# A change to a kernel

A Trainium2 kernel in raw Bass. Each change is traced through the code before it is run; then its result is given, and at the end why.

## The inputs

From the reference program:

~~~python
kernel_name = 'mk_xattn_ffn_d2_seqx_r8_412e62'
~~~

The reference program's inputs, by name, type and shape:

~~~text
x: float32 [8, 128, 256]
ctx_2048: float32 [8, 128, 256]
L0_xattn_encoding: float32 [2, 1, 1, 256, 8]
L0_xattn_Wq: float32 [128, 128]
L0_xattn_bq: float32 [128]
L0_xattn_Wk: float32 [128, 128]
L0_xattn_bk: float32 [128]
L0_xattn_Wv: float32 [128, 128]
L0_xattn_bv: float32 [128]
L0_xattn_Wm: float32 [128, 128]
L0_xattn_bm: float32 [128]
L0_ffn_router_weight: float32 [16, 256]
L0_ffn_e_bias: float32 [16]
L0_ffn_w_up: float32 [16, 256, 128]
L0_ffn_w_down: float32 [16, 128, 256]
L0_ffn_shared_up: float32 [256, 512]
L0_ffn_shared_down: float32 [512, 256]
L1_xattn_Wq: float32 [256, 256]
L1_xattn_Wk: float32 [256, 256]
L1_xattn_Wv: float32 [256, 256]
L1_ffn_W: float32 [256, 256]
L1_ffn_bias: float32 [256]
L1_ffn_rw1: float32 [64, 256]
L1_ffn_rb1: float32 [64]
L1_ffn_rw2: float32 [32, 64]
L1_ffn_rb2: float32 [32]
L1_ffn_A: float32 [16, 16, 256]
L1_ffn_B: float32 [16, 256, 16]
L1_ffn_gates: float32 [16]
~~~

## The kernel

This version passes the check below. Parts that the changes do not touch are left out, as marked.

~~~python
import itertools
import math
from contextlib import ExitStack
import numpy as np
import concourse.bass as bass
from concourse import mybir
F32 = mybir.dt.float32
BF16 = mybir.dt.bfloat16
I32 = mybir.dt.int32
ALU = mybir.AluOpType
ACT = mybir.ActivationFunctionType
AX_X = mybir.AxisListType.X
P = 128
NB = 8
# ... lines 15 to 18 left out
SCALE = HD ** -0.5
TERMS = 6
ROWS = 64
# ... lines 22 to 27 left out
INTER = 128
SHARED = 512
NCH = NE + SHARED // INTER
TOK = NB * P
HALF = TOK // 2
RH = 64
# ... lines 34 to 47 left out
    def then(self, ins):
        self.n += 1
        ins.then_inc(self.sem, 1)
        self.eng.wait_ge(self.sem, self.base + self.n)
# ... lines 52 to 56 left out
def build(nc, t, out):
    with ExitStack() as ctx:
# ... lines 59 to 111 left out
        before = sb("before", [P, P], BF16)
# ... lines 113 to 152 left out
        nrb1 = sb("nrb1", [2 * RH, 2])
        eh = sb("eh", [2 * RH, HALF // 2])
# ... lines 155 to 168 left out
        misc_free = sem("misc_free")
# ... lines 170 to 279 left out
        def tile_w(n, t_):
            at = 2 * (n % 2) + t_
            return f32_of(qstk[0])[:, at * D:(at + 1) * D]
# ... lines 283 to 291 left out
        def gather_buf(b, k):
            at = (2 * b + k) * D + (2 * b + k >= NB) * (NCH - NE) * INTER
            return wup.rearrange("p f e i -> p (f e i)")[:, at:at + D]
# ... lines 295 to 336 left out
                    A_AT[use_] = A_END
                    A_END += banks_of(use_)
        def first_use(start, uses, steps, flags, b):
            if isinstance(b, int):
                return start + sum(count(uses, steps, flags, x) for x in range(b))
            per = count(uses, steps, flags, 1)
            return start + count(uses, steps, flags, 0) - per + per * b
        CHUNK = NCH // 4
        FFN_IN = 16 * (2 * 4 + 2)
        B_EARLY = 6
        N_SHARED = NCH - NE
        SHARED_OF = ((0, 4), (4, 2), (6, 2))
        B_END = A_END
        C_PRO = [("v", 0), ("xT", 0), ("q", 0), ("xT", 1), ("q", 1), ("qT", 0), ("qT", 1)]
        C_GONE = [("v", 0), ("xT", 0), ("xT", 1), ("q", 0), ("qT", 0), ("q", 1), ("qT", 1)]
        C_BANK = {("v", 0): 4, ("xT", 0): 5, ("q", 0): 6, ("xT", 1): 0, ("q", 1): 1, ("qT", 0): 2, ("qT", 1): 2}
        def pro_bank(kind, b):
            return psum[:, C_BANK[kind, b], :]
        def pro_full(kind, b):
            return B_END + C_PRO.index((kind, b)) + 1
        def pro_gone(kind, b):
            return B_END + C_GONE.index((kind, b)) + 1
# ... lines 359 to 365 stand in the diff
                u += {1: [("xT", 2)], 3: [("q", 2)], 4: [("v", 1)], 6: [("qT", 2)]}.get(spot, [])
            u += [("qT", b + 2)] if spot == 3 and 0 < b < NB - 2 else []
            u += [("o", b - 1)] if spot == 4 and b else []
# ... lines 369 to 375 stand in the diff
        def bank_of(*use):
            return misc(C_FIRST + USES.index(use))
        def by_act(use):
            return use[0] in ("dxT", "wide", "v", "xT") and use != ("v", 1)
        def gone_v(*use):
            assert not by_act(use)
            return C_FIRST + len([x for x in USES[:USES.index(use) + 1] if not by_act(x)])
        def gone_a(*use):
            assert by_act(use)
            return len([x for x in USES[:USES.index(use) + 1] if by_act(x)])
        def wait_gone(engine, use):
            if by_act(use):
                engine.wait_ge(x_copied, gone_a(*use))
            else:
                engine.wait_ge(misc_free, gone_v(*use))
        def d_xn(b):
            return sq[:, (b % 2) * D:(b % 2 + 1) * D] if b % 4 >= 2 else xn[b % 2][:]
        N_RAW = 3
        def raw(b):
            return prob[2][:, b * 2 * D:(b + 1) * 2 * D] if b < 2 else f32_of(qstk[2])[:, 0:2 * D]
        def wide_bank(b):
            return bank_of("wide", 7) if b == 7 else psum[:, b - N_RAW, :]
# ... lines 398 to 406 stand in the diff
        def y_banks(c):
            return psum[:, 2:4, :] if c == 0 else psum[:, 7:8, :]
        def shared_rows(c):
            first, n = SHARED_OF[c]
            return slice(first * P, (first + n) * P)
        def shared_width(c):
            return SHARED_OF[c][1] * P
        def stack_rows(par, ten, half):
            return scr[par, ten].rearrange("(k r) n -> r k n", r=P)[:, 4 * half:4 * half + 4, :]
        def parts_count(b):
            return 96 * (b // SETS + 1) + 16 * (b % SETS == 0)
        def ones_of(eng, par):
            halves = vt[par][:].rearrange("m a (g t j) r -> m (a g) t j r", g=2, t=2)
            eng.memset(halves[:, :, 0, :, 24:25], 1.0)
            eng.memset(halves[:, :, 1, :, 17:18], 1.0).then_inc(pv_free, 1)
        def add_factors(eng):
            eng.tensor_tensor(qk[:], rope_ab[:, 0], rope_ab[:, 1], ALU.add).then_inc(qk_ready, 1)
        def take_rest(eng, par):
            eng.tensor_tensor(qk_rest[:], qk[:], parts[par][:, :, 0, :], ALU.subtract).then_inc(rest_done, 1)
        def take_third(eng, par, tens=slice(0, 2)):
            eng.tensor_tensor(parts[par][:, tens, 2, :], qk_rest[:, tens, :], parts[par][:, tens, 1, :], ALU.subtract
                              ).then_inc(lo_done, 1)
        block = ctx.enter_context(nc.Block())
        @block.sync
        def _(sp):
# ... lines 432 to 481 left out
            def max_rows(b, half, ready):
                sp.wait_ge(misc_free, ready)
# ... lines 484 to 512 left out
            for dst, name in ((wc[:], "wc"), (wd[:], "wd"), (wb[:], "wb"), (w1[:], "w1"), (w2[:], "w2"),
                              (nrb1[:, 0:1], "rb1")):
# ... lines 515 to 580 left out
        def _(pe):
# ... lines 582 to 592 left out
            def max_scores(par, pair, banks):
                for nb in range(2):
                    for s in range(2):
                        rows = slice(ROWS * s, ROWS * s + ROWS)
# ... lines 597 to 606 left out
            def scores(b, k, first=False):
# ... lines 608 to 611 left out
                for mb in range(2):
                    for s in range(2):
                        rows = slice(ROWS * s, ROWS * s + ROWS)
# ... lines 615 to 633 left out
            def turn_x(b):
                pe.wait_ge(xn_ready, NB + b + 1)
                if b < 2:
                    pe.wait_ge(misc_free, A_END)
# ... lines 638 to 646 left out
            for use in PROLOGUE[1:]:
                kind, b = use[0:2]
                u = PRO_AT[use]
                if u + banks_of(use) > 3:
                    pe.wait_ge(misc_free, u - 3 + banks_of(use))
# ... lines 652 to 668 left out
            def a_use(use, bank, u):
                kind, b = use[0:2]
                pe.wait_ge(misc_free, u - 3 + banks_of(use))
# ... lines 672 to 802 left out
            project_keys(3)
            up(0, 0)
            up(0, 1)
            experts = []
            for n in range(2 * N_SHARED):
                down(n // N_SHARED, n % N_SHARED)
                if n + 2 < 2 * N_SHARED:
                    up((n + 2) // N_SHARED, (n + 2) % N_SHARED)
                if n in (3, 4):
                    pe.wait_ge(owner_ready, 1)
                    experts.extend(counted(mybir.EngineType.PE, 16 * (n - 3), min(16 * (n - 2), TILES)))
            def products_wide(b, bank):
                pe.wait_ge(x_copied, gone_a("dxT", b))
                for f in range(2):
                    last = nc.tensor.matmul(bank, xnT[:, f, b * P:(b + 1) * P], wd[:, f, :], start=(f == 0), stop=(f == 1))
                return last
            def d_use(kind, n, bank):
                if kind == "dxT":
                    pe.wait_ge(xn_ready, 3 * NB + n + 1)
                    transposes([d_xn(n)[:, f * P:(f + 1) * P] for f in range(2)], bank)
                elif kind == "wide":
                    products_wide(n, bank).then_inc(misc_full, 1)
# ... lines 825 to 837 stand in the diff
                    last.then_inc(misc_full, 1)
            def wait_bank(use):
                i = USES.index(use)
                if i < 2:
                    pe.wait_ge(misc_free, C_FIRST + i - 1)
                else:
                    wait_gone(pe, USES[i - 2])
            def c_use(kind, b, bank):
                if kind == "xT":
                    pe.wait_ge(xn_ready, 2 * NB + b + 1)
                    transposes([xn[b % 2][:, f * P:(f + 1) * P] for f in range(2)], bank)
                elif kind == "q":
                    if b < 2:
                        pe.wait_ge(misc_free, pro_gone("xT", b))
                    else:
                        wait_gone(pe, ("xT", b))
                    for f in range(2):
                        last = nc.tensor.matmul(bank[:, 0:D], xT1[:, f, :], wc[:, f, 0:D], start=(f == 0), stop=(f == 1))
                    last.then_inc(misc_full, 1)
                elif kind == "qT":
                    transposes([qkn[:, 0, f * P:(f + 1) * P] for f in range(2)], bank)
                elif kind == "v":
# ... lines 860 to 866 left out
            def scores_c(b, k):
# ... lines 868 to 874 left out
                if b == 0 and k < 2:
                    pe.wait_ge(stacked_a, k + 1)
                    pe.wait_ge(misc_free, pro_gone("q", 1) if k == 0 else pro_gone("qT", 1))
                if b == 0 and k % 2:
                    pe.wait_ge(stacked_v, k // 2 + 1)
                for pp in range(2):
                    for ch in range(2):
                        for s in range(2):
                            at, rows = 2 * pp + ch, slice(ROWS * s, ROWS * s + ROWS)
                            last = nc.tensor.matmul(exp_buf(k)[:, s, at * P:(at + 1) * P],
# ... lines 885 to 888 left out
            def pv_c(b, par, k):
# ... lines 890 to 893 left out
                for pp in range(2):
                    for j in range(4):
                        h = 4 * pp + j
                        at = 4 * (j % 2) + 2 * pp + j // 2
                        g = 2 * (k % 2) + pp
                        last = nc.tensor.matmul(pv_bank(k // 2)[32 * j:32 * j + 32, g * P:(g + 1) * P],
                                                v[:, 8 * k + h, 8:40], prob[k % 2][:, at * P:(at + 1) * P],
# ... lines 901 to 952 left out
            def place_queries(part, made):
                pe.wait_ge(made, NB + 1)
                for g, kp in itertools.product(range(4), range(2)):
                    rows = slice(32 * g, 32 * g + 32)
# ... lines 957 to 970 left out
            pe.wait_ge(misc_free, pro_gone("q", 0))
# ... lines 972 to 978 left out
            pe.wait_ge(misc_free, pro_gone("q", 1))
# ... lines 980 to 982 left out
            def ring(*use):
                wait_bank(use)
                (d_use if use[0] in ("dxT", "wide", "dh", "dlg") else c_use)(*use, bank_of(*use))
            for b in range(NB):
                for spot in range(2 * C_STEPS):
                    step = spot // 2
                    if spot % 2:
                        pv_c(b, b % 2, step)
                    elif step < C_STEPS - 1:
                        scores_c(b, step + 1)
                    elif b + 1 < NB:
                        scores_c(b + 1, 0)
                    for use in c_uses(b, spot):
                        ring(*use)
            def wide(b):
                products_wide(b, wide_bank(b)).then_inc(wide_done, 1)
            def flip_wxa(b):
                if b >= 2:
                    pe.wait_ge(wt_done, b - 1)
                    pe.wait_ge(result, min(b - 1, N_RAW))
                pe.wait_ge(wxa_done, b + 1)
                for f in range(2):
                    last = nc.tensor.transpose(psum[:, 6 + b % 2, f * P:(f + 1) * P], wxa[b % 4][:, f * P:(f + 1) * P],
                                               eye[:])
                last.then_inc(wt_full, 1)
            def delta(b):
                pe.wait_ge(wt_done, b + 1)
                for f in range(2):
# ... lines 1011 to 1038 stand in the diff
                    flip_wxa(b + 1)
                delta(b)
        @block.scalar
        def _(act):
            def exps(b, k):
                act.wait_ge(st_full, b * PAIRS + k + 1)
                nc.scalar.activation(prob[(b * PAIRS + k) % 3][:], exp_buf(k).rearrange("p a n -> p (a n)"), ACT.Exp,
                                     scale=SCALE).then_inc(exp_done, 1)
            def first_parts(b):
                act.wait_ge(qk_ready, b + 2)
                if b >= 2:
                    act.wait_ge(parts_out[(b - 2) % SETS], parts_count(b - 2))
                nc.scalar.copy(parts[b % 2][:, :, 0, :], qk[:]).then_inc(hi_done, 1)
            def second_parts(b):
                act.wait_ge(rest_done, b + 1)
                nc.scalar.copy(parts[b % 2][:, :, 1, :], qk_rest[:]).then_inc(mid_done, 1)
            def take_values(b):
                u = A_AT["v+wm", b - 1]
                act.wait_ge(misc_full, u + 1)
                if b >= 2:
                    act.wait_ge(pv_done, QUADS * (b - 1))
                nc.scalar.copy(vt[b % 2][:, :, :, 8:16], misc(u)[:, 0:D].rearrange("m (a h d) -> m a h d", a=2, d=HD)
                               ).then_inc(v_taken, 1)
# ... lines 1062 to 1068 left out
            def up_weights(first):
                e = slice(first, first + CHUNK)
                act.dma_start(wup[:, :, e, :], t["wup"][:, :, e, :]).then_inc(ffn_in, 16)
            def down_weights(first):
                e = slice(first, first + CHUNK)
# ... lines 1074 to 1111 left out
            nc.scalar.activation(sc[:], sc[:], ACT.Exp, scale=-1.0).then_inc(sig_ready, 1)
# ... lines 1113 to 1145 left out
            for n in range(TILE_PAIRS):
                if n + 1 < TILE_PAIRS:
                    take_weights(n + 1)
                wide = len(tiles_of(n)) * P
                act.wait_ge(u_full, n + 1)
                nc.scalar.activation(rel[n % 2][:, 0:wide], psum[:, n % 2, 0:wide], ACT.Relu).then_inc(r_done, 1)
                act.wait_ge(r_done, n + 1)
                nc.scalar.activation(act2[n % 2][:, 0:wide], rel[n % 2][:, 0:wide], ACT.Square).then_inc(s_done, 1)
# ... lines 1154 to 1165 left out
            def guess_roots(b):
                act.wait_ge(ss_ready, b + 1)
                nc.scalar.activation(log_s[:], ss[b % 2][:], ACT.Ln, bias=eps_v[:, b:b + 1], scale=1.0
                                     ).then_inc(log_done, 1)
                act.wait_ge(log_done, 2 * b + 1)
                nc.scalar.activation(guess[b % 2][:, 0, :], log_s[:], ACT.Exp, bias=lead[:], scale=-0.5
# ... lines 1172 to 1181 left out
            def second_parts_c(gone, par):
                act.wait_ge(misc_free, gone)
                nc.scalar.copy(parts[par][:, 0, 1, :], qk_rest[:, 0, :]).then_inc(mid_done, 1)
            def take_xT_c(b):
                act.wait_ge(misc_full, full("xT", b))
                nc.scalar.copy(xT1[:], bank_of("xT", b)[:, 0:D].rearrange("p (f n) -> p f n", f=2)).then_inc(x_copied, 1)
            def take_v_c(b):
                act.wait_ge(misc_full, full("v", b))
                act.wait_ge(pv_done, NB * QUADS + (b - 1) * C_STEPS)
                nc.scalar.copy(vt[b % 2][:].rearrange("m a h r -> m (a h) r")[:, :, 8:16],
                               bank_of("v", b)[:, 0:D].rearrange("m (h d) -> m h d", d=HD)).then_inc(x_copied, 1)
            def stack_placed(g):
                act.wait_ge(placed, g + 1)
                nc.scalar.copy(qstk[0][:, 2 * g:2 * g + 2, :].rearrange("p k n -> p (k n)"), psum[:, 4 + g, :]
                               ).then_inc(stacked_a, 1)
            def pro_split(b):
                act.wait_ge(parts_out[b], parts_count(NB - 2 + b))
                first_parts_c(pro_full("qT", b), pro_bank("qT", b), b, None)
                second_parts_c(pro_gone("qT", b), b)
            squares(0, pro_full("q", 0), pro_bank("q", 0))
            guess_roots(0)
            squares(1, pro_full("q", 1), pro_bank("q", 1))
            pro_split(0)
            guess_roots(1)
            for g in (0, 2):
                stack_placed(g)
# ... lines 1208 to 1214 stand in the diff
                nc.scalar.copy(xnT[:, :, b * P:(b + 1) * P], bank_of("dxT", b)[:, 0:D].rearrange("p (f n) -> p f n", f=2)
                               ).then_inc(x_copied, 1)
            def take_wide(b):
                act.wait_ge(misc_full, full("wide", b))
                nc.scalar.copy(raw(b), bank_of("wide", b)).then_inc(x_copied, 1)
            def guess_ln(j, first, n):
                blocks = slice(first, first + n)
                act.wait_ge(ln_ready, j + 1)
                nc.scalar.activation(ln_log[:, blocks], ln_v[:, blocks], ACT.Ln).then_inc(ln_step, 1)
                act.wait_ge(ln_step, 3 * j + 1)
                nc.scalar.activation(ln_g[:, 0, blocks], ln_log[:, blocks], ACT.Exp, bias=lead[:], scale=-0.5
                                     ).then_inc(ln_step, 1)
                act.wait_ge(ln_step, 3 * j + 2)
                nc.scalar.activation(ln_g[:, 1, blocks], ln_g[:, 0, blocks], ACT.Square).then_inc(ln_step, 1)
            def gap_exp(c):
                act.wait_ge(gap_done, c + 1)
                nc.scalar.activation(top_i[:, 0:4], top_i[:, 0:4], ACT.Exp).then_inc(egap_done, 1)
            for b in range(NB):
                for k in range(C_STEPS):
                    act.wait_ge(st_full, NB * PAIRS + b * C_STEPS + k + 1)
                    nc.scalar.activation(prob[k % 2][:], exp_buf(k).rearrange("p a n -> p (a n)"), ACT.Exp,
                                         scale=SCALE).then_inc(exp_done, 1)
                    if k == 0:
                        if b == 1:
                            first_parts_c(full("qT", 2), bank_of("qT", 2), 0, 0)
                            second_parts_c(gone_v("qT", 2), 0)
                        if 0 < b < NB - 2:
                            squares(b + 2, full("q", b + 2), bank_of("q", b + 2))
                        if b == 6:
                            take_dxT(0)
                            take_dxT(1)
                        if b == 7:
                            guess_ln(1, 4, 2)
                    if k == 1:
                        if 0 < b < NB - 2:
                            guess_roots(b + 2)
                        if b + 1 < NB and by_act(("v", b + 1)):
                            take_v_c(b + 1)
                        if b == 6:
                            take_dxT(2)
                            take_dxT(3)
                        if b == 0 and by_act(("xT", 2)):
                            take_xT_c(2)
                    if k == 2:
                        if b == 0:
                            squares(2, full("q", 2), bank_of("q", 2))
                        if b == 5:
                            guess_ln(0, 0, 4)
                        if 0 < b < NB - 2:
# ... lines 1264 to 1272 stand in the diff
                        elif b < NB - 2:
                            second_parts_c(gone_v("qT", b + 2), b % 2)
                        if b + 3 < NB and by_act(("xT", b + 3)):
# ... lines 1276 to 1296 stand in the diff
            gap_exp(1)
            for b in range(2, NB):
                take_wxa(b)
        @block.gpsimd
        def _(pool):
            steps = Steps(pool, pool_step)
            def rotate(ready):
                pool.wait_ge(misc_free, ready)
                add_factors(nc.gpsimd)
            def rest(b, par):
                pool.wait_ge(hi_done, b + 1)
                take_rest(nc.gpsimd, par)
            def third(b, par):
                pool.wait_ge(mid_done, b + 1)
                take_third(nc.gpsimd, par)
            def negate(ready, half):
                pool.wait_ge(misc_free, ready)
                part = [mpart[:, half].rearrange("n b (s q p) -> n b s q p", s=2, q=3)[:, :, :, q, :] for q in range(3)]
                m, x, zero = (v.rearrange("n b (s p) -> n b s p", s=2) for v in (mneg[:, half], mx[:, half], zeros[:]))
                steps.then(nc.gpsimd.tensor_tensor(m, zero, x, ALU.subtract))
                for q in range(2):
                    steps.then(nc.gpsimd.tensor_tensor(part[q], m, zero, ALU.add))
                    steps.then(nc.gpsimd.tensor_tensor(m, m, part[q], ALU.subtract))
                nc.gpsimd.tensor_tensor(part[2], m, zero, ALU.add).then_inc(neg_done, 1)
# ... lines 1321 to 1352 left out
            for b in range(NB):
# ... lines 1354 to 1357 left out
                if b + 3 < NB:
                    rotate(A_AT["k", b + 3] + 1)
                    rest(b + 3, (b + 3) % 2)
                    if b + 4 < NB:
                        pool.wait_ge(misc_free, PRO_AT["q", 2] + 1 if b == 0 else A_AT["q", b + 2] + 1)
# ... lines 1363 to 1380 left out
            for g, (part, (first, n)) in itertools.product(range(4), enumerate(((0, 3), (3, 2), (5, 1)))):
                rows_g = slice(32 * g, 32 * g + 32)
# ... lines 1383 to 1390 left out
                    nc.gpsimd.indirect_dma_start(sorted_x, row_of(slots, k, b), ffn_x(b), None).then_inc(scattered, 16)
            def gather(b):
                for k in range(2):
                    nc.gpsimd.indirect_dma_start(gather_buf(b, k), None, sorted_y, row_of(y_slots, k, b)
                                                 ).then_inc(gathered[b], 16)
            for p in range(CTX_PAIRS):
                pool.wait_ge(k_mid, p + 1)
                nc.gpsimd.tensor_tensor(k_parts(p)[:, :, 2, :], qk_rest[:], k_parts(p)[:, :, 1, :], ALU.subtract
                                        ).then_inc(k_lo, 1)
            def third_c(b):
                pool.wait_ge(mid_done, NB + b + 1)
                take_third(nc.gpsimd, b % 2, 0)
            pool.wait_ge(y_slots_ready, 1)
            for r in range(OUT_DEPTH):
                pool.wait_ge(y_stored[r], 16 * times_of(r, TILE_PAIRS, OUT_DEPTH))
            for b in range(6):
                gather(b)
            third_c(0)
            for b in (6, 7):
                gather(b)
            for b in range(1, NB):
                third_c(b)
# ... lines 1413 to 1419 stand in the diff
                    pool.wait_ge(x_copied, gone_a("wide", b))
                    last = nc.gpsimd.tensor_tensor(xall[:, b, :], xall[:, b, :], raw(b)[:, 0:D], ALU.add)
                last.then_inc(based, 1)
        @block.vector
        def _(dve):
            steps = Steps(dve, dve_step)
            def rsqrt(o, var, scale, eps, n, work=None):
                v, a = work or (rs_v[:, 0:n], rs_a[:, 0:n])
                steps.then(nc.vector.tensor_scalar(v, var, scale * ROOT_GAIN ** 2,
                                                   eps if not isinstance(eps, float) else eps * ROOT_GAIN ** 2,
                                                   ALU.mult, ALU.add))
                steps.then(nc.vector.tensor_scalar(o.bitcast(I32), v.bitcast(I32), -0.5, float(RSQRT_GUESS),
                                                   ALU.mult, ALU.add))
                for gain in (1.0, STEP_GAIN):
                    steps.then(nc.vector.tensor_tensor(a, o, v, ALU.mult))
                    steps.then(nc.vector.tensor_tensor(a, a, o, ALU.mult))
                    steps.then(nc.vector.scalar_tensor_tensor(out=a, in0=a, scalar=-10 / 3 * gain, in1=a,
                                                              op0=ALU.add, op1=ALU.mult))
                    steps.then(nc.vector.scalar_tensor_tensor(out=o, in0=a, scalar=5.0 * gain ** 2, in1=o,
                                                              op0=ALU.add, op1=ALU.mult))
            def rows_of(b):
                return xall[:, b, :] if isinstance(b, int) else xall[:, bass.ds(b, 1), :].rearrange("p o n -> p (o n)")
# ... lines 1442 to 1462 left out
            def factors(ten, bank):
# ... lines 1464 to 1467 left out
                last.then_inc(misc_free, 1)
# ... lines 1469 to 1471 left out
            def row_max(pair, s, bank):
                half, p4 = pair // 4, pair % 4
                nc.vector.tensor_reduce(mx[:, half, :, 4 * s + p4:4 * s + p4 + 1],
                                        bank.rearrange("n (b m) -> n b m", b=2), AX_X, ALU.max).then_inc(misc_free, 1)
            def take_maxT(half, bank):
                nc.vector.tensor_copy(mT[:, half, :], bank.bitcast(BF16)[0:24, 0:D]).then_inc(misc_free, 1)
# ... lines 1478 to 1481 left out
            def flip(b):
# ... lines 1483 to 1485 left out
                nc.vector.reciprocal(den[:].rearrange("p (x t) -> p x t", t=2),
# ... lines 1487 to 1504 left out
            for use in PROLOGUE:
# ... lines 1506 to 1508 left out
                if kind == "cb":
                    nc.vector.tensor_scalar(cb[:], misc(u)[:, 0:1], cols[:, 5:6], None, ALU.add).then_inc(misc_free, 1)
                elif kind == "v":
                    take_values(0, misc(u)).then_inc(misc_free, 1)
# ... lines 1513 to 1517 left out
                else:
# ... lines 1519 to 1521 left out
                    if (kind, b) == ("q", 0):
                        dve.wait_ge(misc_free, u + 1)
# ... lines 1524 to 1536 left out
            def a_use(use, bank, u):
# ... lines 1538 to 1553 left out
                else:
                    if b + 1 < NB:
                        dve.wait_ge(v_taken, b + 1)
                    if b:
                        add_output(b - 1, bank).then_inc(misc_free, 1)
                    else:
                        nc.vector.drain().then_inc(misc_free, 1)
            for b in range(NB):
                for spot in range(2 * PAIRS):
# ... lines 1563 to 1576 left out
                    if spot == 9 and b == NB - 1:
                        dve.wait_ge(misc_free, A_AT["v+wm", b] + 1)
# ... lines 1579 to 1616 left out
            steps.then(nc.vector.reciprocal(sc[:], sc[:]))
# ... lines 1618 to 1674 left out
            def expert_weights():
# ... lines 1676 to 1682 left out
                steps.then(nc.vector.reciprocal(top[1][:], top[0][:]))
# ... lines 1684 to 1687 left out
            steps.then(nc.vector.tensor_scalar(nrb1[:, 1:2], nrb1[:, 0:1], -1.0, None, ALU.mult))
# ... lines 1689 to 1746 left out
            def scale_queries(b, bank):
# ... lines 1748 to 1753 left out
                nc.vector.tensor_tensor(heads(qkn[:, 0]), heads(bank[:, 0:D]),
                                        rs[:].unsqueeze(2).broadcast_to((P, 32, HD)), ALU.mult).then_inc(misc_free, 1)
            def c_use(kind, par, bank, b):
                if kind == "xT":
                    nc.vector.tensor_copy(xT1[:], bank[:, 0:D].rearrange("p (f n) -> p f n", f=2)
                                          ).then_inc(misc_free, 1)
                elif kind == "q":
# ... lines 1761 to 1764 left out
                    elif b == 7:
                        dve.wait_ge(misc_free, gone_v("o", 3))
                        ln_stats(0, 4)
                    scale_queries(b, bank)
                elif kind == "qT":
# ... lines 1770 to 1773 left out
                    nc.vector.tensor_tensor(qk_rest[:, 0, :], bank[:, 0:D], parts[par][:, 0, 0, :], ALU.subtract
                                            ).then_inc(misc_free, 1)
                elif kind == "v":
                    nc.vector.tensor_copy(vt[par][:].rearrange("m a h r -> m (a h) r")[:, :, 8:16],
                                          bank[:, 0:D].rearrange("m (h d) -> m h d", d=HD)).then_inc(misc_free, 1)
                else:
                    nc.vector.tensor_tensor(rows_of(b), bank[:, 0:D], rows_of(b), ALU.add).then_inc(misc_free, 1)
            def divide_c(b, i):
# ... lines 1782 to 1785 left out
                steps.then(nc.vector.reciprocal(den[:, 0:16], cells[:, :, HD]))
# ... lines 1787 to 1837 left out
            center(3, 1)
            def filled(*use):
                dve.wait_ge(misc_full, full(*use))
                return bank_of(*use)
            def ln_stats(first, n):
                blocks = slice(first, first + n)
                steps.then(bn_stats_of(first, n))
                for b in range(first, first + n):
                    last = nc.vector.bn_aggr(mv[:, b, :], stats[:, b, :])
                steps.then(last)
                nc.vector.tensor_scalar(ln_v[:, blocks], mv[:, blocks, 1], float(HD), HD * LN_EPS, ALU.mult, ALU.add
                                        ).then_inc(ln_ready, 1)
            def ln_roots(j, first, n):
                blocks = slice(first, first + n)
                dve.wait_ge(ln_step, 3 * j + 3)
                steps.then(nc.vector.tensor_tensor(rs_a[:, blocks], ln_v[:, blocks], ln_g[:, 1, blocks], ALU.mult))
                steps.then(nc.vector.scalar_tensor_tensor(out=rstd[:, blocks], in0=rs_a[:, blocks], scalar=3 * HD / KAPPA,
                                                          in1=ln_g[:, 0, blocks], op0=ALU.subtract, op1=ALU.mult,
                                                          reverse0=True))
            def ln_normalize(b):
                if b >= 4:
                    dve.wait_ge(misc_full, full("dxT", b - 4))
# ... lines 1860 to 1871 stand in the diff
                row = rows[:, NE:2 * NE].unsqueeze(1).broadcast_to((P, 4, NE))
                nc.vector.tensor_tensor(lg, bank[:, 0:4 * NE].rearrange("p (b e) -> p b e", e=NE), row, ALU.add
                                        ).then_inc(misc_free, 1)
            def first_picks(n):
                lg, h0 = sel_s[:, 0:4, :], hot[0][:, 0:4, :]
                dve.wait_ge(misc_free, gone_v("dlg", n))
                pick(h0, top[0][:, 0:4], lg, 4, NE)
                drop(lg, h0)
            def second_picks():
                lg, h1 = sel_s[:, 0:4, :], hot[1][:, 0:4, :]
                pick(h1, top[1][:, 0:4], lg, 4, NE)
                nc.vector.tensor_tensor(top_i[:, 0:4], top[1][:, 0:4], top[0][:, 0:4], ALU.subtract
                                        ).then_inc(gap_done, 1)
            def weights_of(c):
                h0, h1 = hot[0][:, 0:4, :], hot[1][:, 0:4, :]
                dve.wait_ge(egap_done, c + 1)
                steps.then(nc.vector.tensor_scalar(top[0][:, 0:4], top_i[:, 0:4], 1.0, None, ALU.add))
                steps.then(nc.vector.reciprocal(top[0][:, 0:4], top[0][:, 0:4]))
                steps.then(nc.vector.tensor_tensor(top[1][:, 0:4], top_i[:, 0:4], top[0][:, 0:4], ALU.mult))
                steps.then(nc.vector.tensor_tensor(h0, h0, spread(top[0][:, 0:4], 4, NE), ALU.mult))
                steps.then(nc.vector.tensor_tensor(h1, h1, spread(top[1][:, 0:4], 4, NE), ALU.mult))
                steps.then(nc.vector.tensor_tensor(comb[:, 4 * c:4 * c + 4, :], h0, h1, ALU.add))
            for b in range(NB):
                for spot in range(2 * C_STEPS):
                    if spot in (3, 7):
                        divide_c(b, spot // 7)
                    if b == 5 and spot == 3:
                        ln_roots(0, 0, 4)
                        ln_normalize(0)
                        ln_normalize(1)
                    for kind, n in c_uses(b, spot):
                        if by_act((kind, n)) or kind == "dh":
# ... lines 1904 to 1915 stand in the diff
                    if spot == 4 and b + 4 < NB:
                        add_experts(b + 4, 1)
                    if b == 5 and spot == 4:
                        ln_normalize(2)
                        ln_normalize(3)
                    if b == 6 and spot == 4:
# ... lines 1922 to 1929 stand in the diff
                else:
                    dve.wait_ge(x_copied, gone_a("wide", b))
                if b >= 4:
                    dve.wait_ge(wt_full, b - 3)
                src = raw(b) if b < N_RAW else wide_bank(b)
                nc.vector.tensor_tensor(wxa[b % 4][:].rearrange("p (e r) -> p e r", e=NE),
                                        src[:, D:2 * D].rearrange("p (e r) -> p e r", e=NE),
                                        spread(comb[:, b, :], NE, D // NE), ALU.mult).then_inc(wxa_done, 1)
            def finish(b):
                dve.wait_ge(delta_done, b + 1)
                dve.wait_ge(based, b + 1)
                nc.vector.tensor_tensor(xall[:, b, :], delta_bank(b), xall[:, b, :], ALU.add).then_inc(result, 1)
            dve.wait_ge(misc_free, gone_v("o", 6))
            ln_stats(6, 1)
# ... lines 1944 to 1955 stand in the diff
            take_logits(1)
# ... lines 1957 to 1970 stand in the diff
    a = {k: np.asarray(v) for k, v in inp.items()}
    half, p4, s, d = np.meshgrid(np.arange(2), np.arange(4), np.arange(2), np.arange(HD), indexing="ij")
    c0 = (16 * d + 8 * half + 4 * s + p4).ravel()
    c0_rot = (16 * (d ^ 1) + 8 * half + 4 * s + p4).ravel()
    dd = d.ravel()
    k_, s_, d_ = np.meshgrid(np.arange(PAIRS), np.arange(2), np.arange(HD), indexing="ij")
    v0 = (16 * d_ + 8 * (k_ // 4) + 4 * s_ + k_ % 4).ravel()
    j_, g_, e_ = np.meshgrid(np.arange(4), np.arange(4), np.arange(HD), indexing="ij")
    kk = 2 * g_ + j_ // 2
    o0 = (16 * e_ + 8 * (kk // 4) + 4 * (j_ % 2) + kk % 4).ravel()
    wq, wk, wv, wm = (a[f"L0_xattn_W{x}"] for x in "qkvm")
    bq, bk, bv, bm = (a[f"L0_xattn_b{x}"] for x in "qkvm")
    wa = np.concatenate([wq[c0].T, wq[c0_rot].T, wk[c0].T, wk[c0_rot].T, wv[v0].T, wm[:, o0].T], axis=1)
    sign = np.where(dd % 2, 1.0, -1.0).astype(np.float32)
    one = (((np.arange(P) % 16) >= 5) & ((np.arange(P) % 16) < 11)).astype(np.float32)
    cols = np.stack([bq[c0], bq[c0_rot], bk[c0], bk[c0_rot], bv[o0], bm, sign, one], axis=1)
    enc = a["L0_xattn_encoding"].reshape(2, D, HD)
    rope = np.concatenate([enc[0].T[dd], enc[1].T[dd]], axis=1)
    bf16 = mybir.dt.np(BF16)
    def blocks(w):
        return w.reshape(2, P, -1).transpose(1, 0, 2)
    up = a["L0_ffn_w_up"].reshape(NE, 2, P, INTER).transpose(2, 1, 0, 3)
# ... lines 1993 to 2027 left out
~~~

## The check

Each version is built for the chip and then run in the instruction-level simulator with its race detector on. The run must end, and the outputs must be finite and agree with the reference within bounds. A version can fail by a data race, a semaphore race, a deadlock, NaN or inf, wrong values, a read of memory that it has not written, or a refusal by the build. The simulator fills memory that was never written with NaN and refuses most reads of bytes that still belong to an earlier tile.

## Change 1, to the kernel above

~~~diff
--- before.py
+++ after.py
@@ -359,7 +359,7 @@
         C_STEPS = 4
         C_FIRST = B_END + len(C_PRO)
         D_EARLY = {(5, 7): [("dxT", 0), ("dxT", 1)], (6, 1): [("dxT", 2), ("dxT", 3)], (6, 3): [("wide", 0)],
-                   (6, 5): [("dh", 0)], (7, 1): [("dlg", 0)], (7, 3): [("dxT", 4), ("dxT", 5)], (7, 5): [("dh", 1)]}
+                   (6, 5): [("dh", 0)], (7, 3): [("dlg", 0)]}
         def c_uses(b, spot):
             u = [("v", b + 1)] if spot == 0 and 0 < b < NB - 1 else []
             if b == 0:
@@ -369,7 +369,8 @@
             u += [("xT", b + 3)] if spot == 5 and b + 3 < NB else []
             u += [("q", b + 3)] if spot == 7 and b + 3 < NB else []
             return u + D_EARLY.get((b, spot), [])
-        D_USES = [("o", 7), ("dxT", 6), ("dxT", 7), ("dh", 2), ("wide", 1), ("dlg", 1), ("wide", 2), ("wide", 7)]
+        D_USES = [("wide", 1), ("o", 7), ("dxT", 4), ("dxT", 5), ("dxT", 6), ("dxT", 7), ("dh", 1), ("wide", 2),
+                  ("dlg", 1), ("wide", 7)]
         USES = [use_ for b_ in range(NB) for spot_ in range(2 * C_STEPS) for use_ in c_uses(b_, spot_)] + D_USES
         def full(*use):
             return C_FIRST + USES.index(use) + 1
@@ -398,9 +399,7 @@
         def delta_bank(b):
             return psum[:, 6 + b % 2, D:2 * D] if b < N_RAW else wide_bank(b)[:, 0:D]
         def dh_blocks(n):
-            return ((0, 1, 2, 3), (4, 5), (6, 7))[n]
-        def dh_cols(n):
-            return (slice(0, 2 * P), slice(0, P), slice(P, 2 * P))[n]
+            return range(4 * n, 4 * n + 4)
         def xt_bank(b):
             return psum[:, 4 + b % 2, :]
         wm_bank, lg_bank, rank_bank = psum[:, 6, 0:D], psum[:, 7, 0:NB * NE], psum[:, 6, 0:P + NE]
@@ -825,13 +824,13 @@
                 elif kind == "dh":
                     pe.wait_ge(x_copied, gone_a("dxT", dh_blocks(n)[-1]))
                     for i, b in enumerate(dh_blocks(n)):
-                        at = dh_cols(n).start + i // 2 * P
+                        at = i // 2 * P
                         for f in range(2):
                             last = nc.tensor.matmul(bank[RH * (i % 2):RH * (i % 2) + RH, at:at + P], w1[:, f, :],
                                                     xnT[:, f, b * P:(b + 1) * P], start=(f == 0), stop=(f == 1))
                     last.then_inc(misc_full, 1)
                 else:
-                    pe.wait_ge(misc_free, gone_v("dh", 2 * n))
+                    pe.wait_ge(misc_free, gone_v("dh", n))
                     for j in range(4):
                         last = nc.tensor.matmul(bank[:, j * NE:(j + 1) * NE], eh[:, (j // 2) * P:(j // 2 + 1) * P],
                                                 w2[:, j % 2, :], start=True, stop=True)
@@ -1011,28 +1010,28 @@
                     last = nc.tensor.matmul(delta_bank(b), wxaT[b % 2][:, f, :], wb[:, f, :],
                                             start=(f == 0 and b < N_RAW), stop=(f == 1), skip_group_check=True)
                 last.then_inc(delta_done, 1)
+            ring("wide", 1)
+            ring("o", 7)
             pe.wait_ge(exp_done, NB * (PAIRS + C_STEPS) + 1)
             wide(3)
-            ring("o", 7)
             wide(4)
-            ring("dxT", 6)
-            ring("dxT", 7)
-            ring("dh", 2)
-            ring("wide", 1)
+            for b in range(4, NB):
+                ring("dxT", b)
+            ring("dh", 1)
+            wide(5)
+            ring("wide", 2)
             ring("dlg", 1)
-            ring("wide", 2)
             pe.wait_ge(pv_free, 3 * NB + 2)
             flip_wxa(0)
             flip_wxa(1)
+            wide(6)
             delta(0)
             delta(1)
-            wide(5)
             flip_wxa(2)
             flip_wxa(3)
+            ring("wide", 7)
             delta(2)
             delta(3)
-            wide(6)
-            ring("wide", 7)
             flip_wxa(4)
             for b in range(4, NB):
                 if b + 1 < NB:
@@ -1208,7 +1207,7 @@
             pro_split(1)
             def silu_exp(n):
                 act.wait_ge(misc_full, full("dh", n))
-                nc.scalar.activation(eh[:, dh_cols(n)], bank_of("dh", n)[:, dh_cols(n)], ACT.Exp, bias=nrb1[:, 1:2], scale=-1.0
+                nc.scalar.activation(eh[:], bank_of("dh", n)[:, 0:2 * P], ACT.Exp, bias=nrb1[:, 1:2], scale=-1.0
                                      ).then_inc(eh_done, 1)
             def take_dxT(b):
                 act.wait_ge(misc_full, full("dxT", b))
@@ -1264,9 +1263,6 @@
                             first_parts_c(full("qT", b + 2), bank_of("qT", b + 2), b % 2, (b + 1) // 2)
                         if b == 6:
                             take_wide(0)
-                        if b == 7:
-                            take_dxT(4)
-                            take_dxT(5)
                     if k == 3:
                         if b == 0:
                             guess_roots(2)
@@ -1276,21 +1272,19 @@
                             take_xT_c(b + 3)
                         if b == 6:
                             silu_exp(0)
-                        if b == 7:
-                            silu_exp(1)
             def take_wxa(b):
                 act.wait_ge(wt_full, b + 1)
                 if b >= 2:
                     act.wait_ge(delta_done, b - 1)
                 nc.scalar.copy(wxaT[b % 2][:], psum[:, 6 + b % 2, 0:D].rearrange("p (f n) -> p f n", f=2)
                                ).then_inc(wt_done, 1)
+            take_wide(1)
             guess_ln(2, 6, 1)
             guess_ln(3, 7, 1)
-            take_dxT(6)
-            take_dxT(7)
-            silu_exp(2)
+            for b in range(4, NB):
+                take_dxT(b)
+            silu_exp(1)
             gap_exp(0)
-            take_wide(1)
             take_wide(2)
             take_wxa(0)
             take_wxa(1)
@@ -1413,7 +1407,7 @@
             for b in range(NB):
                 pool.wait_ge(xn_ready, 3 * NB + b + 1)
                 if b == 4:
-                    pool.wait_ge(misc_free, gone_v("dh", 2))
+                    pool.wait_ge(misc_free, gone_v("dh", 1))
                 last = nc.gpsimd.tensor_tensor(xall[:, b, :], xall[:, b, :], rows[:, 4 * NE:4 * NE + D], ALU.add)
                 if b < N_RAW:
                     steps.then(last)
@@ -1860,12 +1854,11 @@
                 nc.vector.tensor_scalar(d_xn(b), xall[:, b, :], mv[:, b, 0:1], rstd[:, b:b + 1], ALU.subtract, ALU.mult
                                         ).then_inc(xn_ready, 1)
             def silu(n):
-                at = dh_cols(n)
                 dve.wait_ge(eh_done, n + 1)
-                steps.then(nc.vector.tensor_scalar(eh[:, at], eh[:, at], 1.0, None, ALU.add))
-                steps.then(nc.vector.reciprocal(eh[:, at], eh[:, at]))
-                nc.vector.scalar_tensor_tensor(out=eh[:, at], in0=bank_of("dh", n)[:, at], scalar=nrb1[:, 0:1],
-                                               in1=eh[:, at], op0=ALU.add, op1=ALU.mult).then_inc(misc_free, 1)
+                steps.then(nc.vector.tensor_scalar(eh[:], eh[:], 1.0, None, ALU.add))
+                steps.then(nc.vector.reciprocal(eh[:], eh[:]))
+                nc.vector.scalar_tensor_tensor(out=eh[:], in0=bank_of("dh", n)[:, 0:2 * P], scalar=nrb1[:, 0:1],
+                                               in1=eh[:], op0=ALU.add, op1=ALU.mult).then_inc(misc_free, 1)
             def take_logits(n):
                 bank = filled("dlg", n)
                 lg = sel_s[:, 0:4, :]
@@ -1904,12 +1897,7 @@
                             continue
                         if kind == "dlg":
                             take_logits(n)
-                            ln_roots(1, 4, 2)
-                            ln_normalize(4)
-                            ln_normalize(5)
                             continue
-                        if kind == "o" and b == 7:
-                            first_picks(0)
                         if kind == "v" and b:
                             dve.wait_ge(pv_done, NB * QUADS + b * C_STEPS)
                         c_use(kind, n % 2, filled(kind, n), n)
@@ -1922,8 +1910,6 @@
                         dve.wait_ge(misc_free, gone_v("o", 5))
                         ln_stats(4, 2)
                         silu(0)
-                    if b == 7 and spot == 5:
-                        silu(1)
             def weigh(b):
                 if b >= N_RAW:
                     dve.wait_ge(wide_done, b - N_RAW + 1) if b < 7 else dve.wait_ge(misc_full, full("wide", 7))
@@ -1944,12 +1930,16 @@
             c_use("o", 1, filled("o", 7), 7)
             dve.wait_ge(misc_free, gone_v("o", 7))
             ln_stats(7, 1)
+            ln_roots(1, 4, 2)
+            ln_normalize(4)
+            ln_normalize(5)
             ln_roots(2, 6, 1)
             ln_normalize(6)
             ln_roots(3, 7, 1)
             ln_normalize(7)
+            first_picks(0)
             second_picks()
-            silu(2)
+            silu(1)
             weights_of(0)
             weigh(0)
             weigh(1)
@@ -1957,14 +1947,16 @@
             first_picks(1)
             weigh(2)
             weigh(3)
+            second_picks()
             finish(0)
+            weights_of(1)
             finish(1)
-            second_picks()
-            weights_of(1)
+            weigh(4)
+            weigh(5)
             finish(2)
+            weigh(6)
             finish(3)
-            for b in range(4, NB):
-                weigh(b)
+            weigh(7)
             for b in range(4, NB):
                 finish(b)
 def layouts(inp):
~~~

### Trace

1. Hunks in diff order.
 - `D_EARLY`: `dxT 4`, `dxT 5` and `dh 1` leave batch 7; `dlg 0` moves from (7,1) to (7,3).
 - `D_USES`: new order `wide 1, o 7, dxT 4..7, dh 1, wide 2, dlg 1, wide 7`; there are now two `dh` uses, not three.
 - `dh_blocks`: `range(4n, 4n+4)`; `dh_cols` is gone. This touches `eh` columns and the `dh` bank columns.
 - `d_use` (PE): `at = i // 2 * P`; `dlg` waits `gone_v("dh", n)`.
 - PE tail: `ring`, `wide`, `flip_wxa` and `delta` calls are reordered. Banks: ring banks, 0 to 3, 6 and 7; semaphores `misc_full`, `wide_done`.
 - ACT: `silu_exp` over all of `eh`; the batch-7 `take_dxT` and `silu_exp(1)` are removed; the tail becomes `take_wide(1)`, two `guess_ln`, `take_dxT` 4 to 7, `silu_exp(1)`.
 - Pool: at b = 4 it waits `gone_v("dh", 1)`.
 - DVE: `silu` over all of `eh`; the batch-7 picks, normalizations and `silu(1)` move to the tail; `second_picks`, `weights_of` and `weigh` are reordered.

2. Names first: does anything printed still call `dh_cols`? Its callers were `d_use`, `silu_exp` and `silu`, and all three are rewritten. `dh_blocks(n)[-1]` on a range gives 3 and 7. `USES.index` is asked for `dh 0`, `dh 1`, `dlg 0` and `dlg 1`, and each of them is listed.

3. The order of `misc_full` against `USES`. From batch 6 on, `c_uses` gives `v 7` at spot 0, `dxT 2, dxT 3` at 1, `wide 0` at 3, `o 5` at 4, `dh 0` at 5; then in batch 7 `dlg 0` at 3 and `o 6` at 4. The PE tail rings `wide 1`, `o 7`, `dxT 4` to `dxT 7`, `dh 1`, `wide 2`, `dlg 1`, `wide 7`, the same sequence as `D_USES`. `full(...)` therefore agrees with the PE's issue order.

4. The order of `misc_free` and `x_copied`. The DVE frees `o 5`, `dh 0` (`silu(0)` at (6,4), after `o 5`), `dlg 0`, `o 6`, then `o 7`, `dh 1` and `dlg 1`. That is the order of the uses that are not `by_act`. ACT's tail copies are `wide 1`, `dxT 4..7`, `wide 2`, again the order in `USES`. The counts name the right copies.

5. `eh` is now shared whole by n = 0 and n = 1. Can `silu_exp(1)` overwrite `eh` while `dlg 0` reads it? It waits `full("dh", 1)`, and `dlg 0` comes before `dh 1` on the PE. The Trainium skill's page "TensorE: Matmul & The Clock Gate" states that matmuls complete in program order, so the reads are over. The DVE write in `silu(1)` waits `eh_done >= 2`, behind that same point.

6. The four `dh` groups share one bank. Row halves of 64 cover whole quadrants, and each pair f = 0, f = 1 finishes before the next `start`. By the skill's PSUM page `first_mm` clears bits and not data, so finished columns keep their sums.

7. The PE tail, one instruction at a time.
 - `ring("wide", 1)`: `wait_bank` asks for use i-2, `dlg 0`, freed by `take_logits(0)` in the DVE loop. `products_wide(1, ...)` waits `gone_a("dxT", 1)`, copied by ACT in batch 6. It issues.
 - `ring("o", 7)`: it waits for `o 6` to be gone, which the DVE loop supplies. The body of the `o` use is left out; its operands come from batch 7's `divide_c`, issued in the DVE loop.
 - `pe.wait_ge(exp_done, NB * (PAIRS + C_STEPS) + 1)`: the count stands one above the loop exponentials, and the line is untouched. The extra increment is in code left out, probably an earlier one.
 - `wide(3)`: it waits `gone_a("dxT", 3)`, met in batch 6.
 - `wide(4)`: it is still here as a context line, above `for b in range(4, NB): ring("dxT", b)`.

8. What does `wide(4)` wait for? `products_wide` opens with `pe.wait_ge(x_copied, gone_a("dxT", b))`, with b = 4. `gone_a("dxT", 4)` counts the `by_act` uses up to and including `dxT 4`. Call the count at `wide 0` X. Then `wide 1` is X + 1 and `dxT 4` is X + 2, so the PE needs `x_copied >= X + 2`.

9. Who can bring `x_copied` to X + 2? After `take_wide(0)` (X), ACT's tail runs `take_wide(1)`, which gives X + 1. The next increment is in `take_dxT(4)`, which opens with `act.wait_ge(misc_full, full("dxT", 4))`. That `misc_full` value comes from the transposes of `ring("dxT", 4)`. On the PE this stands after `wide(4)` in the same instruction stream, and the PE is stopped at the wait.

10. Could some other increment stand in? The printed increments of `x_copied` are in `take_xT_c`, `take_v_c`, `take_dxT` and `take_wide`. The first two are finished by batch 6, since `xT` ends at `b + 3 < NB` and `v 7` is taken at b = 6. `take_wide(2)` stands behind `take_dxT` and `silu_exp(1)` on ACT. A `dxT 4` ring issued in the loop would have met it, but the `(7, 3): [("dxT", 4), ("dxT", 5)]` entry is what the diff removes from `D_EARLY`. No path is left.

11. The rest of the machine at that point. The DVE goes through `ln_normalize(4)` to `ln_normalize(7)`, because `misc_full` already covers `dxT 0` to `dxT 3` and the `guess_ln` calls do not depend on `dxT 4`. It runs `first_picks(0)` and `second_picks()`, then `silu(1)` stops at `eh_done >= 2`. ACT stops in `take_dxT(4)`. Pool stops at b = 1 on `gone_a("wide", 1)` only until X + 1 arrives, passes it, and waits at b = 2 for `wide 2`. All wait on the PE, which waits on ACT.

12. Remaining places, briefly. `wide(5)` and `wide(6)` now follow all `dxT` rings, so their waits would be met. `weigh(4)` to `weigh(7)` wait on `wt_full` b - 3, which is 1 to 4, and the PE flips 0 to 3 stand before them. The move of `dlg 0` to (7,3) waits on `silu(0)` from batch 6. `sel_s` holds the logits until the later `first_picks(0)`; no printed line overwrites them.

13. Weighing. No race is visible before the tail: banks 0 and 1 are entered behind `exp_done`, and ring banks behind `wait_bank`. The cycle of steps 8 and 9 holds on every schedule: PE `wide(4)` waits for ACT's copy of `dxT 4`, which waits for a transpose queued behind `wide(4)`. The forecast is that the run stops there.

Verdict before the run: it deadlocks (chance of passing: 3 in 100).

### Result

The version deadlocked.

~~~text
DeadlockException: Deadlock detected!
simulate(): machine quiescent with 34 timeline(s) still parked — deadlock:
  core 0 I-3483: parked on SemWait { wait: SyncWait { sync_type: semaphore, id: 174, ant_name: Some("x_copied"), wait_mode: sem_ge_imm, wait_value: Some(19), wait_reg: None }, receive_overhead_ns: 29 }
  core 0 I-402: parked on SemWait { wait: SyncWait { sync_type: semaphore, id: 178, ant_name: Some("result"), wait_mode: sem_ge_imm, wait_value: Some(1), wait_reg: None }, receive_overhead_ns: 0 }
  core 0 I-4564: parked on SemWait { wait: SyncWait { sync_type: semaphore, id: 110, ant_name: Some("misc_full"), wait_mode: sem_ge_imm, wait_value: Some(219), wait_reg: None }, receive_overhead_ns: 8 }
[cut]
~~~

## Trying a fix

Steps 8 and 9 found this fault. The parked `x_copied` wait for 19 is the PE's in `wide(4)`: 17 copies through `wide 0`, then `wide 1`, then `dxT 4`. A repair must issue `wide(4)` after `ring("dxT", 4)`; beside `wide(5)` it keeps the `wide_done` order.

~~~diff
--- before.py
+++ after.py
@@ -1015,8 +1015,8 @@
             pe.wait_ge(exp_done, NB * (PAIRS + C_STEPS) + 1)
             wide(3)
-            wide(4)
             for b in range(4, NB):
                 ring("dxT", b)
             ring("dh", 1)
+            wide(4)
             wide(5)
             ring("wide", 2)
~~~

`ring("dh", 1)` already waits for the copy of `dxT 7`, so the count 19 is met when `wide(4)` issues. The increments of `wide_done` still come as 3, 4, 5, 6, and `misc_full` does not move. The tail traced on from there has a finish for every wait. What remains is a race that the deadlock hid, likely only in left-out uses of banks 2 and 3 or of `eh`; that weighs little. Chance of passing: 87 in 100.

The patched version passed the check.

The pass confirms that the cycle is gone, and that no second fault behind it trips the check; the patched version was not run on a chip. It cures the fault, by order alone, and keeps every other part of the change. It gives up the place of `wide(4)` ahead of the transposes. Any other place after `ring("dxT", 4)` and before `wide(5)` would also break the cycle; none of those was run.

## Why change 1 failed

The deciding rule comes from the code: a wait on an in-order stream cannot need a later instruction of that stream.

The kernel before the change also ran `wide(4)` before its tail `dxT` rings. It was protected because `D_EARLY` issued `dxT 4` at (7, 3) and ACT copied it in batch 7.

The same waits are in the program, so a chip would hang too (not run).

The trace in hindsight. Steps 8 and 9 decided it, and they hold: the run parks at their wait, and the patched version, which moves only `wide(4)`, passes.

Step 7 rested on left-out lines for the body of `o` and guessed that the extra `exp_done` increment is "probably an earlier one". The failing run parks past both places, so it shows that both are supplied, though not where that increment stands.

The remarks of step 12 on the later `weigh` order lie beyond the stop. The failing run does not test them; the patched version runs through them and passes.

To carry over. When producers are moved out of an earlier loop into a tail, recheck every consumer left in that tail: on an in-order engine, a wait that counts another engine's copy must stand after every instruction of its own stream which that copy needs.
